# A change to a kernel

A Trainium2 kernel in raw Bass. Each change is traced through the code before it is run; then its result is given, and at the end why.

## The inputs

From the reference program:

~~~python
kernel_name = 'mk_vit_tower_cls_d2_tok_img4096_r4_eeacc0'
~~~

The reference program's inputs, by name, type and shape:

~~~text
x: float32 [32, 128, 64, 2]
cls_tok: float32 [1, 1, 1024]
L0_tok_log_dt: float32 [128, 2]
L0_tok_Lambda: float32 [64, 2]
L0_attn_Wqk_w: float32 [256, 1024]
L0_attn_Wqk_b: float32 [256]
L0_attn_Wv_w: float32 [128, 1024]
L0_attn_Wv_b: float32 [128]
L0_attn_Wo_w: float32 [1024, 128]
L0_attn_Wo_b: float32 [1024]
L0_ffn_W_org: float32 [1024, 1024]
L0_ffn_lora_down: float32 [8, 1024, 64]
L0_ffn_lora_up: float32 [8, 64, 1024]
L0_ffn_lora_keys: float32 [8, 128]
L0_ffn_Wq: float32 [128, 1024]
L1_attn_eta: float32 [1]
L1_ffn_gamma: float32 [1024]
L1_ffn_beta: float32 [1024]
L1_ffn_w1: float32 [1024, 1024]
L1_ffn_b1: float32 [1024]
L1_ffn_w3: float32 [1024, 1024]
L1_ffn_b3: float32 [1024]
~~~

## The kernel

This version passes the check below. Parts that the changes do not touch are left out, as marked.

~~~python
from contextlib import ExitStack
import math
import concourse.bass as bass
from concourse import mybir
F32 = mybir.dt.float32
BF16 = mybir.dt.bfloat16
I32 = mybir.dt.int32
F16 = mybir.dt.float16
ALU = mybir.AluOpType
ACT = mybir.ActivationFunctionType
X = mybir.AxisListType.X
P = 128
B, T, N, D = 32, 128, 64, 1024
# ... lines 14 to 42 left out
def after(eng, sem, count):
    if not isinstance(count, int) or count > 0:
        eng.wait_ge(sem, count)
# ... lines 46 to 49 left out
def pipeline(eng, stages, head, tail, total=B, unroll=2):
    offsets = [offset for _, offset in stages]
    def step(turn, k, static):
        for stage, offset in stages:
            if not static or 0 <= unroll * turn + k + offset < total:
                stage(unroll * turn + k + offset, turn + (k + offset) // unroll, (k + offset) % unroll)
    for i in range(-max(offsets), head):
        step(i // unroll, i % unroll, True)
    with eng.Fori(head // unroll, tail // unroll) as turn:
        for k in range(unroll):
            step(turn, k, False)
    for i in range(tail, total - min(offsets)):
        step(i // unroll, i % unroll, True)
def token_phase(nc, x, log_dt, lam_in, x0_dram, ident, w, dram):
    with ExitStack() as ctx:
# ... lines 65 to 130 left out
        with nc.Block() as block:
            @block.sync
            def _(sp):
# ... lines 134 to 136 left out
                def store(i):
# ... lines 138 to 141 left out
                for i in range(groups):
                    store(i)
# ... lines 144 to 485 left out
def attend_phase(nc, w, ident, carried, dram):
    with ExitStack() as ctx:
# ... lines 488 to 519 left out
        wop = sb("wop", [P, 2, D], F16)
# ... lines 521 to 529 left out
        with ExitStack() as sub:
# ... lines 531 to 534 left out
            x0, x0r, x1 = ([room[:, 2 * n + k, :] for k in range(2)] for n in range(3))
# ... lines 536 to 545 left out
            xTh, xTl = pair16[:, 0], pair16[:, 1]
            free = w["wqkv"][:].rearrange("p j t k -> p (j t k)")
            PK = HEADS * KEYS
            p = [free[:, i * PK:(i + 1) * PK].rearrange("p (h k) -> p h k", h=HEADS) for i in range(2)]
            qT = sb2("qT", [P, P])
            kEO = sb2("kEO", [P, 2, P])
            top, top2, ntop = sb2("top", [P, HEADS]), sb2("top2", [P, HEADS]), sb2("ntop", [P, HEADS])
            pT = sb2("pT", [P, HEADS, P])
            setup = pT[:].rearrange("p h k -> p (h k)")
            square, diag = setup[:, 0:P], setup[:, P:3 * P + 2 * HEADS]
            both = setup[:, 4 * P:4 * P + 2 * HEADS].rearrange("p (c h) -> p c h", c=2)
            o1 = free[:, 2 * PK:2 * PK + HEADS * (HD + 1)].rearrange("p (h e) -> p h e", h=HEADS)
            o2 = sb2("o2", [P, HEADS, HD + 1])
            rs, rstd8 = sb2("rs", [P, HEADS]), sb2("rstd8", [P, 1])
            rstd18 = sb2("rstd18", [P, 1])
            xl1h, xl1l = ([room[:, 8 + i, :].bitcast(F16)[:, k * D:(k + 1) * D] for i in range(2)] for k in range(2))
            ones16 = sb2("ones16", [P, 1], F16)
            nb0, nb1 = sb2("nb0", [P, 1]), sb2("nb1", [P, 1])
            ao = sb2("ao", [P, P])
            aoTh, aoTl = sb2("aoTh", [P, P], F16), sb2("aoTl", [P, P], F16)
            vnew, means = small[:, 256:256 + P + 2 * HEADS], qkv[:, 2, 0:KT]
            def stats(dve, tag, done, src, st, mv):
                dve.bn_stats(st[:, 0, :], src[:, 0:D // 2])
                dve.bn_stats(st[:, 1, :], src[:, D // 2:D]).then_inc(s[tag + "_bn"], 1)
                dve.wait_ge(s[tag + "_bn"], done + 1)
                dve.memset(tick[:], 0.0)
                dve.bn_aggr(mv[:], st[:]).then_inc(s[tag + "_mv"], 1)
            with nc.Block() as block:
                @block.sync
                def _(sp):
                    def ffn_in(b, turn, k):
                        if not isinstance(b, int) or b >= KT:
                            return
                        for t in range(2 * b, min(2 * b + 2, KT)):
                            sp.dma_start(w["raw_org"][:, t, :], dram["org"][t * P:(t + 1) * P, :]).then_inc(s["ffn"], 16)
                        for kt in range(4 * b - 16, 4 * b - 12):
                            if 0 <= kt < KT:
                                sp.dma_start(w["raw_down"][:, kt, :].rearrange("p (e r) -> p e r", e=EXPERTS),
                                             dram["down"][:, kt * P:(kt + 1) * P, :].rearrange("e p r -> p e r"))\
                                  .then_inc(s["ffn"], 16)
                        for j in range(2 * b - 12, 2 * b - 10):
                            if 0 <= j < RT:
                                sp.dma_start(w["raw_up"][:, j, :],
                                             dram["up"].rearrange("e r o -> (e r) o")[j * P:(j + 1) * P, :]).then_inc(s["ffn"], 16)
                    def bias_rows(b, turn, k):
                        if isinstance(b, int) and b == 1:
                            sp.wait_ge(s["pieces"], 1)
                            for n in range(3):
                                sp.dma_start(bo3[n:n + 1, :], piece[:, n, :]).then_inc(s["bo3"], 16)
                    def quant_in(b, turn, k):
                        if k == 0:
                            after(sp, s["qw"], turn)
                            for n, m in enumerate(("w1", "w3")):
                                sp.dma_start(raw[64 * n:64 * n + 64, :], dram[m][bass.ds(turn * 64, 64), :]).then_inc(s["raw"], 16)
                    def quant_out(b, turn, k):
                        if k == 1:
                            sp.wait_ge(s["qw"], turn + 1)
                            for n, m in enumerate(("q1", "q3")):
                                sp.dma_start(dram[m][bass.ds(turn * 64, 64), :], q16[64 * n:64 * n + 64, :]).then_inc(s["qstored"], 16)
                    def load(b, turn, k):
                        after(sp, s["xl"], b - 1)
                        sp.dma_start(x0[k][:], dram["x0"][b]).then_inc(s[f"x0_{k}"], 16)
                    def reload(b, turn, k):
                        after(sp, s["x1"], b - 1)
                        if isinstance(b, int) and b < 2:
                            sp.wait_ge(s["c"], 1)
                        sp.dma_start(x0r[k][:], dram["x0"][b]).then_inc(s[f"x0r_{k}"], 16)
                    def turn_h(b, turn, k):
                        sp.wait_ge(s["ones16"], 1)
                        sp.wait_ge(s["xh"], b + 1)
                        sp.wait_ge(s["qkv"], b + 1)
                        sp.dma_start_transpose(xTh, xh).then_inc(s["xTh"], 16)
                    def turn_l(b, turn, k):
                        sp.wait_ge(s["ones16"], 1)
                        sp.wait_ge(s["xlow"], b + 1)
                        sp.dma_start_transpose(xTl, xlow).then_inc(s["xTl"], 16)
                    def store(b, turn, k):
                        sp.wait_ge(s["x1"], b + 1)
                        sp.dma_start(dram["x1"][b], x1[k % 2][:]).then_inc(s[f"stored{k % 2}"], 16)
                    def store_pair(b, turn, k):
                        sp.wait_ge(s["xl1l"], b + 1)
                        sp.dma_start(dram["xp"][b], room[:, 8 + k % 2, :].bitcast(F16)).then_inc(s[f"paired{k % 2}"], 16)
                    sp.dma_start(bo8, dram["bo"].rearrange("(t k) -> t k", k=P)).then_inc(s["bo8"], 16)
                    pipeline(sp, [(store_pair, -5), (load, 3), (turn_h, 1), (turn_l, 1), (store, -3), (reload, 0),
                                  (ffn_in, 0), (bias_rows, 0), (quant_out, -1), (quant_in, 1)], 8, 28)
                    sp.dma_start(bo[:], dram["bo"].partition_broadcast(P)).then_inc(s["bo"], 16)
                    sp.wait_ge(s["bo"], 16)
                    sp.wait_ge(s["ffn"], 16 * (KT + KT + RT))
                    sp.wait_ge(s["bo3"], 48)
                    sp.wait_ge(s["qstored"], 32 * KT * 2)
                    for odd in range(2):
                        sp.wait_ge(s[f"stored{odd}"], 16 * (B // 2))
                        sp.wait_ge(s[f"paired{odd}"], 16 * (B // 2))
                @block.tensor
                def _(pe):
                    def column(b, j):
                        out = qkv[:, j, :] if j < 2 else vnew
                        for kt in range(KT):
                            for part in range(2):
                                l, r = ((wpair[:, part, j, kt, :], xTh[:, kt, :]) if j < 2 else
                                        (xTh[:, kt, :], wvp[:, part, kt, :]))
                                pe.matmul(out, l, r, start=(kt == 0 and part == 0), stop=False)
                        if j == 0:
                            pe.wait_ge(s["xTl"], 16 * (b + 1))
                        for kt in range(KT):
                            l, r = ((wpair[:, 0, j, kt, :], xTl[:, kt, :]) if j < 2 else (xTl[:, kt, :], wvp[:, 0, kt, :]))
                            last = pe.matmul(out, l, r, start=False, stop=(kt == KT - 1))
                        return last
                    def project_q(b, turn, k):
                        pe.wait_ge(s["xTh"], 16 * (b + 1))
                        if isinstance(b, int) and b == 0:
                            pe.wait_ge(s["wlow"], 1)
                        after(pe, s["qk"], b)
                        after(pe, s["mean"], b - 4)
                        column(b, 0)
                    def project_kv(b, turn, k):
                        column(b, 1)
                        after(pe, s["kv"], b)
                        after(pe, s["o2"], b - 1)
                        if isinstance(b, int) and b == 0:
                            pe.wait_ge(s["wlow"], 2)
                        column(b, 2).then_inc(s["qkv"], 1)
                    def turn_p(b, turn, k):
                        pe.wait_ge(s["p"], b + 1)
                        after(pe, s["pT"], b)
                        for h in range(HEADS):
                            last = pe.transpose(big[:, h, :], p[k % 2][:, h, 0:P], ident[:])
                        last.then_inc(s["pt"], 1)
                    def pairs(b, part):
                        for parity in range(2):
                            for g in (part, part + 2):
                                rows = slice(32 * g, 32 * g + 32)
                                last = pe.matmul(scores[:, 2 * g + parity, :], qT[rows, :], kEO[rows, parity, :],
                                                 start=True, stop=True)
                        last.then_inc(s[f"s{part}"], 1)
                    def score0(b, turn, k):
                        pe.wait_ge(s["qk"], b + 1)
                        after(pe, s["p"], b)
                        pairs(b, 0)
                    def score1(b, turn, k):
                        pe.wait_ge(s["s0"], b + 1)
                        pairs(b, 1)
                    def values(b, turn, k):
                        pe.wait_ge(s["pT"], b + 1)
                        pe.wait_ge(s["kv"], capped(b + 2))
                        for h in range(HEADS):
                            last = pe.matmul(small[:, h * (HD + 1):(h + 1) * (HD + 1)], pT[:, h, :],
                                             vall[:, bass.ds(b, 1), :, h].rearrange("p a e -> p (a e)"),
                                             start=True, stop=True)
                        last.then_inc(s["pv"], 1)
                    def mean_x(b, turn, k):
                        pe.wait_ge(s["xl1l"], b + 1)
                        pe.wait_ge(s["qk"], capped(b + 5))
                        after(pe, s["mean"], b)
                        for kt in range(KT):
                            cols = slice(kt * P, (kt + 1) * P)
                            pe.matmul(means[:, kt:kt + 1], xl1h[k % 2][:, cols], ones16[:], start=True, stop=False)
                            last = pe.matmul(means[:, kt:kt + 1], xl1l[k % 2][:, cols], ones16[:], start=False, stop=True)
                        last.then_inc(s["meant"], 1)
                    def turn_o(b, turn, k):
                        pe.wait_ge(s["ao"], b + 1)
                        after(pe, s["x1"], b)
                        pe.transpose(y[:, 0:P], ao[:], ident[:]).then_inc(s["aot"], 1)
                    def out_project(b, turn, k):
                        pe.wait_ge(s["aoTl"], b + 1)
                        if isinstance(b, int) and b == 0:
                            pe.wait_ge(s["wlow"], 3)
                            pe.wait_ge(s["bo3"], 48)
                        for half in range(2):
                            cols = slice(half * 512, half * 512 + 512)
                            pe.matmul(y[:, cols], aoTh[:], wop[:, 0, cols], start=True, stop=False)
                            pe.matmul(y[:, cols], aoTh[:], wop[:, 1, cols], start=False, stop=False)
                            pe.matmul(y[:, cols], aoTl[:], wop[:, 0, cols], start=False, stop=False)
                            last = pe.matmul(y[:, cols], ones3[:], bo3[:, cols], start=False, stop=True)
                        last.then_inc(s["y"], 1)
                    cT = w["class_xT"]
                    for j, name in enumerate(("wq", "wk")):
                        for kt in range(KT):
                            last = pe.matmul(scores[:, j, 0:1], w[name][:, kt, :], cT[:, kt, 0:1], start=(kt == 0), stop=(kt == KT - 1))
                    last.then_inc(s["qkc"], 1)
                    for kt in range(KT):
                        last = pe.matmul(prologue["vc"], cT[:, kt, :], w["wv"][:, kt, :], start=(kt == 0), stop=(kt == KT - 1))
                    last.then_inc(s["vcp"], 1)
                    pe.wait_ge(s["ones16"], 1)
                    pe.wait_ge(s["square"], 1)
                    pe.wait_ge(s["diag"], 1)
                    pe.matmul(prologue["crow"], square, diag, start=True, stop=True).then_inc(s["crow"], 1)
                    for c, flat in enumerate((w["flat_q"], w["flat_k"])):
                        for kt in range(KT):
                            last = pe.matmul(prologue["U"].rearrange("p (t c h) -> p t c h", t=KT, c=2)[:, kt, c, :],
                                             flat[:, kt * P:(kt + 1) * P], both[:, c, :], start=True, stop=True)
                    last.then_inc(s["U"], 1)
                    pipeline(pe, [(project_q, 0), (turn_o, -2), (project_kv, 0), (turn_p, -1), (out_project, -2), (score0, 0),
                                  (mean_x, -4), (score1, 0), (values, -1)], 8, 28)
                @block.scalar
                def _(act):
# ... lines 742 to 753 left out
                    def norm_1(b, turn, k):
                        act.wait_ge(s["nb1"], b + 1)
                        after(act, s["xl1l"], b)
                        act.activation(xl1[:], x1[k % 2][:], ACT.Identity, bias=nb1[:], scale=rstd18[:]).then_inc(s["xl1"], 1)
# ... lines 758 to 793 left out
                    act.activation(wop[:, 0], w["wo"], ACT.Copy, scale=wscale[:, 0:1]).then_inc(s["whi"], 1)
                    act.wait_ge(s["consts"], 1)
                    pipeline(act, [(high_1, -4), (exps, -1), (o_out, -2), (keys, 0), (norm_x, 2), (p_out, -1), (norm_1, -3),
                                   (high, 2), (integers, 0), (sizes, -5)], 8, 28)
                @block.gpsimd
                def _(pool):
# ... lines 800 to 841 left out
                    pipeline(pool, [(pow1, -3), (pow0, 3)], 8, 28)
                @block.vector
                def _(dve):
# ... lines 845 to 891 left out
                    def low_weights(n):
# ... lines 893 to 898 left out
                        else:
                            stt(wop[:, 1], w["wo"], wscale[:, 0:1], wop[:, 0], ALU.mult, ALU.subtract).then_inc(s["wlow"], 1)
# ... lines 901 to 932 left out
                    def residual(b, turn, k):
# ... lines 934 to 937 left out
                        dve.scalar_tensor_tensor(x1[k][:], y[:], yun[:], x0r[k][:], ALU.mult, ALU.add).then_inc(s["x1"], 1)
                    def stats_1(b, turn, k):
                        dve.wait_ge(s["x1"], b + 1)
                        after(dve, s["nb1"], b)
                        stats(dve, "l1", b, x1[k], st1, mv1)
# ... lines 943 to 993 left out
                    pipeline(dve, [(stats_1, -3), (o_low, -2), (low_1, -4), (keep, 0), (norm_a, 3), (prepare, 3), (quantum, 0),
# ... lines 995 to 1271 left out
def last_phase(nc, w, ident, carried, dram):
    with ExitStack() as ctx:
# ... lines 1274 to 1280 left out
        x1 = [sb(f"x1_{i}", [P, D]) for i in range(2)]
# ... lines 1282 to 1339 left out
        with ExitStack() as sub:
            s = Sems(nc, sub, "tw")
            with nc.Block() as block:
                @block.sync
                def _(sp):
# ... lines 1345 to 1356 left out
                    def load(b, turn, odd):
                        after(sp, s["x2_1"], b - 1)
                        sp.dma_start(x1[odd][:], dram["x1"][b]).then_inc(s[f"x1_{odd}"], 16)
# ... lines 1360 to 1382 left out
                    def store(b, turn, odd):
# ... lines 1384 to 1387 left out
                    pipeline(sp, [(load_row, -1), (turn_q, -2), (turn_m, -1), (load_xt, 1), (load, 1), (store, -3),
# ... lines 1389 to 1391 left out
                def _(pe):
# ... lines 1393 to 1510 left out
                    pipeline(pe, [(down, 0), (base(0, 0, 2), 0), (linear1, -2), (base(0, 2, KT), 0), (class_turn, -1), (logits, -1),
# ... lines 1512 to 1514 left out
                def _(act):
# ... lines 1516 to 1552 left out
                    pipeline(act, [(high, -1), (sum_m, -1), (gelu, -2), (exps, -1), (round2, -2), (p_out, -1),
                                   (exp_row, -1), (round1, -1)], 6, 28)
                @block.gpsimd
                def _(pool):
# ... lines 1557 to 1568 left out
                    pipeline(pool, [(pow3, -1), (pow2, 0), (pow_class, 0)], 6, 28)
                @block.vector
                def _(dve):
# ... lines 1572 to 1694 left out
                    def out_y(half):
                        def stage(b, turn, odd):
# ... lines 1697 to 1701 left out
                            dve.scalar_tensor_tensor(x2[:, cols], y[:, cols], carried["scale"][:, 3:4], x1[odd][:, cols],
# ... lines 1703 to 1728 left out
                    pipeline(dve, [(norm2, -1), (post2, -3), (low_m, -1), (class_out, -1), (add_o, -3), (class_key, -1), (scale_u, 0),
# ... lines 1730 to 1804 left out
def tower_program(nc, x, cls_tok, log_dt, lam, wqk, bqk, wv, bv, wo, bo, worg, down, up, keys, wq, eta,
# ... lines 1806 to 1812 left out
    with ExitStack() as ctx:
# ... lines 1814 to 1837 left out
        with ExitStack() as sub:
# ... lines 1839 to 1850 left out
            attend_phase(nc, w, ident, carried, {"cls": cls_tok, "bo": bo, "x0": x0_dram, "x1": x1_dram, "xp": xp_dram,
                                                 "org": worg, "down": down, "up": up, "w1": w1, "w3": w3, "q1": q_dram[0],
                                                 "q3": q_dram[1], "s1": s_dram[0], "s3": s_dram[1]})
        last_phase(nc, w, ident, carried, {"gamma": gamma, "beta": beta, "b1": b1, "b3": b3, "eta": eta,
                                           "x1": x1_dram, "xp": xp_dram, "xc": xc_dram, "out": out})
# ... lines 1856 to 1873 left out
~~~

## The check

Each version is built for the chip and then run in the instruction-level simulator with its race detector on. The run must end, and the outputs must be finite and agree with the reference within bounds. A version can fail by a data race, a semaphore race, a deadlock, NaN or inf, wrong values, a read of memory that it has not written, or a refusal by the build. The simulator fills memory that was never written with NaN and refuses most reads of bytes that still belong to an earlier tile.

## Change 1, to the kernel above

~~~diff
--- before.py
+++ after.py
@@ -652,6 +652,9 @@
                             last = pe.matmul(out, l, r, start=False, stop=(kt == KT - 1))
                         return last
                     def project_q(b, turn, k):
+                        after(pe, s["x1"], b - 2)
+                        for n in range(5):
+                            pe.matmul(y[:, 512:], wop[:, 0, 0:P], wop[:, 0, 0:512], start=True, stop=True)
                         pe.wait_ge(s["xTh"], 16 * (b + 1))
                         if isinstance(b, int) and b == 0:
                             pe.wait_ge(s["wlow"], 1)
~~~

### Trace

1. The diff has one hunk, at the head of `project_q` on the tensor queue. It adds a wait `after(pe, s["x1"], b - 2)`. It then adds five matmuls into `y[:, 512:]`, the second 2 KiB half of `y`. Stationary operand is `wop[:, 0, 0:P]`, moving operand `wop[:, 0, 0:512]`. No increment, buffer or index elsewhere changes.

2. Are the operands legal? `wop` is `[P, 2, D]` F16 in SBUF. The stationary slice is [128, 128], the moving slice [128, 512] and the output [128, 512] fp32, which fills one bank. `out_project` already uses `wop[:, 0, cols]` as a moving operand of that width into the same columns. The shapes hold.

3. Does the new write damage an unread `y`? At step i the PE order is `project_q(i)`, `turn_o(i-2)`, ..., `out_project(i-2)`. Before `project_q(3)` the last `y` is out_project(0) from step 2, read by `residual(0)`, which increments `x1` to 1. The new wait asks for 3 - 2 = 1. For b = 10 the last `y` is index 7, and the wait is for 8. For b = 31 it is index 28, and the wait is for 29. At b = 0, 1, 2 the count is at most 0 and no wait is issued, but no out_project precedes them. The steady state is ordered, and so is the bank against the vector read.

4. Does the partial sum suffer? In `out_project` the first matmul of each half has `start=True`, which clears the bits of that bank and overwrites. `turn_o` writes columns 0 to 127, the other bank. The dummy product never enters a sum, whether finite or not.

5. Could the wait deadlock? `project_q(b)` needs residual(b-3). On the vector queue `stats_1` has offset -3 and stands first; at step b it waits for `x1` at b-2, so residual(b-3) must already have been issued by step b-1. Its `y` comes from PE step b-1. The vector's `keep` at step b-1 belongs to index b-1. `turn_h(b)` waits `s["qkv"]` at b+1, and `project_q(b)` itself waits for that transpose, so that count is reachable without PE step b, given a prologue increment in left-out lines. No printed edge from project_q(b) back to residual(b-3) appears.

6. Who writes `wop[:, 0]` before the first read? The writer is the scalar engine: `act.activation(wop[:, 0], w["wo"], ACT.Copy, scale=wscale[:, 0:1]).then_inc(s["whi"], 1)`, late in its prologue. The vector engine's `stt(wop[:, 1], ..., wop[:, 0], ...)` follows and increments `wlow`. The original reader, out_project(0), waits `s["wlow"], 3` first, and that covers both halves.

7. Does the PE hold such an order at `project_q(0)`? Its printed waits so far in this block are `ones16`, `square` and `diag`, then the U matmuls. The new wait has count -2 and vanishes. The five matmuls are issued next, ahead of `s["xTh"], 16` and of `s["wlow"], 1`. Even that `wlow` 1 would not cover `wop`. No wait on `whi` is printed on the PE. The Trainium skill's overview says that engines run in parallel and synchronise only through semaphores, so the scalar write and the PE read are unordered. The increments of `ones16`, `square` and `diag` lie in left-out lines; that one of them follows `whi` cannot be seen, and the separate later `wlow` 3 gate speaks against it.

8. Is the bank free at b = 0? The views `prologue["U"]`, `["crow"]` and `["vc"]` are defined in left-out lines. If one lies in `y[:, 512:]`, its reader would also race the dummies. This stays undecided.

9. Later trips: from b = 3 the `x1` wait implies out_project(0), hence `wlow` 3, and `wop` is settled. For b = 1 and 2 the PE has passed `wlow` 2 and, in `score0(0)`, `qk` 1, which the scalar engine raises after its Copy into `wop[:, 0]`. The fault is therefore confined to the first trip, b = 0.

10. Ranking: the missing order between the scalar engine's write of `wop[:, 0]` and the PE read at b = 0 is met first. If the read comes ahead in time it also meets unwritten bytes, but the lack of ordering holds on either schedule. The forecast is a data race on `wop[:, 0]`, with reservation for the hidden prologue increments.

Verdict before the run: it fails with a data race (chance of passing: 17 in 100).

### Result

The version failed with a data race.

~~~text
RaceCondition: Single-core race (core 0)
READ(at_wop) without proper synchronization with prior op WRITE(at_wop) which is Activation instruction #224, but this READ is only synchronized with Activation instructions through #222.
Prior Instruction I-4049 : ACT Activation out=[dt.float16@at_wop_set:[[2048, 128], [1, 1024]]] in=[dt.float32@w_small_set+3072:[[5120, 128], [1, 1024]], 0, dt.float32@w_wscale_set:[[2, 128], [1, 1]], 0] func=ActivationFunctionType.Copy  update:S[at_whi]++1
Current Instruction I-1892 :  PE Matmult out=[dt.float32@at_y_set+512:[[1024, 128], [1, 512]]] in=[dt.float16@at_wop_set:[[2048, 128], [1, 512]], dt.float16@at_wop_set:[[2048, 128], [1, 128]]] start_tensor_calc=True stop_tensor_calc=True tile_size=(128, 128) tile_position=(0, 0) 
~~~

## Trying a fix

Step 7 found it. The earlier WRITE(at_wop) is Activation instruction #224, the Copy that updates `at_whi`. The current PE read holds both `wop[:, 0]` operands and is ordered only through #222. The repair can supply the `wlow` 3 order that `out_project(0)` already uses, before the first dummy.

~~~diff
--- before.py
+++ after.py
@@ -654,4 +654,6 @@
                     def project_q(b, turn, k):
                         after(pe, s["x1"], b - 2)
+                        if isinstance(b, int) and b == 0:
+                            pe.wait_ge(s["wlow"], 3)
                         for n in range(5):
                             pe.matmul(y[:, 512:], wop[:, 0, 0:P], wop[:, 0, 0:512], start=True, stop=True)
~~~

The vector engine reads the scalar engine's `wop[:, 0]` before `wlow` reaches 3, so the wait orders that write before all dummy reads, on trips 1 and 2 as well. Two risks remain. The third `low_weights` call may stand behind vector work that needs `project_q(0)`, which would deadlock. A prologue view may still lie in `y[:, 512:]` with a reader that `wlow` does not cover. Both rest on left-out lines. Chance of passing: 74 in 100.

The patched version passed the check.

The run confirms that the `wlow` 3 wait cures the fault and that neither guessed risk, a deadlock or a prologue reader in `y[:, 512:]`, fails the check; the patched version was not run on a chip. All five dummies stay on every trip. The wait orders more than the dummies need: `project_q(0)` now also waits for the low half `wop[:, 1]`, which no dummy reads. The waits for `wlow` 1, 2 and 3 further down are now redundant.

## Why change 1 failed

The rule, from the Trainium skill's overview, is that engines are ordered only through semaphores. In the kernel before the change, `pe.wait_ge(s["wlow"], 3)` in `out_project` protected the tensor engine's first read of `wop`. The change put the dummies' reads of `wop[:, 0]` ahead of that wait. The message does not name the trip; b = 0 is likely.

On a chip the read may see bytes half written, but the product lands in `y[:, 512:]`. There `out_project` starts with `start=True`, which the skill's PSUM page says clears the bits and overwrites, and no printed line reads the dummy product. The reported pair is thus an objection of the checker. Whether a prologue view shares that bank is not printed.

The trace in hindsight. The forecast was right, and step 7 decided it. Recounted: b = 3, 10 and 31 ask for `x1` 1, 8 and 29, matching out_project 0, 7 and 28. The first result settles the doubt about the hidden increments: they carry the order only to #222, short of #224. The patched version ends without a deadlock, which bears out step 5 for the `x1` wait, and its one wait at b = 0 covers b = 1 and 2 of step 9 as well. Step 8 rested on left-out lines and stays open for the failing version: with the new wait no race on that bank was reported, but the wait itself may supply the order.

To carry over. When an instruction is put ahead of a pipeline stage's waits, find the writer of each operand and the wait that orders it on every trip, and look first at the opening trips, where a helper such as `after` emits nothing for a count of zero or less.
